# Layer-1 context bias moved from the XW matmul to the residual on GpSimd, with the mask jobs and GpSimd steps re-timed

A Trainium2 kernel in raw Bass, reviewed for correctness before it was run.

## The reference

~~~python
import numpy as np
import jax
import jax.numpy as jnp
def _softmax(x, axis=-1):
    return jax.nn.softmax(x, axis=axis)
def _gelu(x):
    return jax.nn.gelu(x, approximate=True)
def _silu(x):
    return jax.nn.silu(x)
def _sigmoid(x):
    return jax.nn.sigmoid(x)
def _layernorm(x, axis=-1, eps=1e-05):
    m = jnp.mean(x, axis=axis, keepdims=True)
    v = jnp.var(x, axis=axis, keepdims=True)
    return (x - m) / jnp.sqrt(v + eps)
def _scatter_add(tgt, idx, src, axis=0):
    return tgt.at[idx].add(src)
def _segment_sum(src, seg, n):
    return jax.ops.segment_sum(src, seg, n)
kernel_name = 'mk_adj_seq_d2_adj_r2_1f9991'
def setup_inputs(seed: int=0):
    np.random.seed(seed)
    _w = jnp.asarray
    def _rec_inputs():
        import jax
        import jax.numpy as jnp
        _gk = jax.random.key(seed)
        x = 7.22e-05 + 1 * jax.random.normal(jax.random.fold_in(_gk, 1), (16, 512, 256), jnp.float32)
        _a = jax.random.bernoulli(jax.random.fold_in(_gk, 2), 0.0078125, (16, 512, 512))
        _a = jnp.logical_or(_a, jnp.swapaxes(_a, -1, -2))
        _a = jnp.logical_or(_a, jnp.eye(512, dtype=bool))
        adj = _a.astype(jnp.int32)
        return (x, adj)
    x, adj = _rec_inputs()
    def _L0_gnn_setup():
        import jax, jax.numpy as jnp
        import numpy as np
        B, N, E, FF, L = (8, 1024, 256, 128, 2)
        LN_EPS = 1e-05
        SCALE = float(np.sqrt(FF))
        def layer_norm(x, g, b):
            m = jnp.mean(x, axis=-1, keepdims=True)
            v = jnp.mean(jnp.square(x - m), axis=-1, keepdims=True)
            return (x - m) * jax.lax.rsqrt(v + LN_EPS) * g + b
        key = jax.random.key(seed)
        ks = jax.random.split(key, 9)
        s = 0.02
        node_fts = jax.random.normal(ks[0], (B, N, E), jnp.float32)
        rel_edges = jax.random.randint(ks[1], (B, N, N), 0, 2, jnp.int32)
        Wq = jax.random.normal(ks[2], (L, FF, E), jnp.float32) * s
        bq = jnp.zeros((L, FF), jnp.float32)
        Wk = jax.random.normal(ks[3], (L, FF, E), jnp.float32) * s
        bk = jnp.zeros((L, FF), jnp.float32)
        Wc = jax.random.normal(ks[4], (L, E, E), jnp.float32) * s
        ln_g = jnp.ones((L, E), jnp.float32)
        ln_b = jnp.zeros((L, E), jnp.float32)
        return {'node_fts': node_fts, 'rel_edges': rel_edges, 'Wq': Wq, 'bq': bq, 'Wk': Wk, 'bk': bk, 'Wc': Wc, 'ln_g': ln_g, 'ln_b': ln_b}
    _L0_gnn_all = _L0_gnn_setup()
    _L0_gnn_in = {k: v for k, v in _L0_gnn_all.items() if k in ('Wq', 'bq', 'Wk', 'bk', 'Wc', 'ln_g', 'ln_b')}
    del _L0_gnn_all
    def _L1_gnn_setup():
        import jax, jax.numpy as jnp
        import numpy as np
        B, N, D, H = (4, 1024, 256, 8)
        HD = D // H
        EPS = 1e-05
        key = jax.random.key(seed)
        ks = jax.random.split(key, 12)
        x = jax.random.normal(ks[0], (B, N, D), dtype=jnp.float32)
        adj = jax.random.randint(ks[1], (B, N, N), 0, 2, dtype=jnp.int32)
        adj = jnp.maximum(adj, jnp.eye(N, dtype=jnp.int32)[None, :, :])
        s = 1.0 / np.sqrt(D)
        Wq = jax.random.uniform(ks[2], (D, D), jnp.float32, -s, s)
        bq = jnp.zeros((D,), jnp.float32)
        Wk = jax.random.uniform(ks[3], (D, D), jnp.float32, -s, s)
        bk = jnp.zeros((D,), jnp.float32)
        Wv = jax.random.uniform(ks[4], (D, D), jnp.float32, -s, s)
        bv = jnp.zeros((D,), jnp.float32)
        Wo = jax.random.uniform(ks[5], (D, D), jnp.float32, -s, s)
        bo = jnp.zeros((D,), jnp.float32)
        gamma = jnp.ones((D,), jnp.float32)
        beta = jnp.zeros((D,), jnp.float32)
        return {'x': x, 'adj': adj, 'Wq': Wq, 'bq': bq, 'Wk': Wk, 'bk': bk, 'Wv': Wv, 'bv': bv, 'Wo': Wo, 'bo': bo, 'gamma': gamma, 'beta': beta}
    _L1_gnn_all = _L1_gnn_setup()
    _L1_gnn_in = {k: v for k, v in _L1_gnn_all.items() if k in ('Wq', 'bq', 'Wk', 'bk', 'Wv', 'bv', 'Wo', 'bo', 'gamma', 'beta')}
    del _L1_gnn_all
    return {'x': x, 'adj': adj, 'L0_gnn_Wq': _L0_gnn_in['Wq'], 'L0_gnn_bq': _L0_gnn_in['bq'], 'L0_gnn_Wk': _L0_gnn_in['Wk'], 'L0_gnn_bk': _L0_gnn_in['bk'], 'L0_gnn_Wc': _L0_gnn_in['Wc'], 'L0_gnn_ln_g': _L0_gnn_in['ln_g'], 'L0_gnn_ln_b': _L0_gnn_in['ln_b'], 'L1_gnn_Wq': _L1_gnn_in['Wq'], 'L1_gnn_bq': _L1_gnn_in['bq'], 'L1_gnn_Wk': _L1_gnn_in['Wk'], 'L1_gnn_bk': _L1_gnn_in['bk'], 'L1_gnn_Wv': _L1_gnn_in['Wv'], 'L1_gnn_bv': _L1_gnn_in['bv'], 'L1_gnn_Wo': _L1_gnn_in['Wo'], 'L1_gnn_bo': _L1_gnn_in['bo'], 'L1_gnn_gamma': _L1_gnn_in['gamma'], 'L1_gnn_beta': _L1_gnn_in['beta']}
def reference(x, adj, L0_gnn_Wq, L0_gnn_bq, L0_gnn_Wk, L0_gnn_bk, L0_gnn_Wc, L0_gnn_ln_g, L0_gnn_ln_b, L1_gnn_Wq, L1_gnn_bq, L1_gnn_Wk, L1_gnn_bk, L1_gnn_Wv, L1_gnn_bv, L1_gnn_Wo, L1_gnn_bo, L1_gnn_gamma, L1_gnn_beta):
    import jax
    import jax.numpy as jnp
    def _L0_gnn_ref(node_fts, rel_edges, Wq, bq, Wk, bk, Wc, ln_g, ln_b):
        import jax, jax.numpy as jnp
        import numpy as np
        B, N, E, FF, L = (8, 1024, 256, 128, 2)
        LN_EPS = 1e-05
        SCALE = float(np.sqrt(FF))
        def layer_norm(x, g, b):
            m = jnp.mean(x, axis=-1, keepdims=True)
            v = jnp.mean(jnp.square(x - m), axis=-1, keepdims=True)
            return (x - m) * jax.lax.rsqrt(v + LN_EPS) * g + b
        x = node_fts
        mask = rel_edges == 0
        for k in range(L):
            q = jnp.einsum('bnd,fd->bnf', x, Wq[k]) + bq[k]
            kk = jnp.einsum('bnd,fd->bnf', x, Wk[k]) + bk[k]
            scores = jnp.einsum('bof,bif->boi', q, kk) / SCALE
            scores = jnp.where(mask, -10000000000.0, scores)
            attn = jax.nn.softmax(scores, axis=2)
            attn = jnp.where(mask, 0.0, attn)
            ctx = jnp.einsum('boi,bid->bod', attn, x)
            ctx = jnp.einsum('bnd,ed->bne', ctx, Wc[k])
            x = layer_norm(x + ctx, ln_g[k], ln_b[k])
        return x
    def _L1_gnn_ref(x, adj, Wq, bq, Wk, bk, Wv, bv, Wo, bo, gamma, beta):
        import jax, jax.numpy as jnp
        import numpy as np
        B, N, D, H = (4, 1024, 256, 8)
        HD = D // H
        EPS = 1e-05
        b, n, d = x.shape
        scale = 1.0 / np.sqrt(HD).astype(np.float32)
        q = (x @ Wq + bq).reshape(b, n, H, HD)
        k = (x @ Wk + bk).reshape(b, n, H, HD)
        v = (x @ Wv + bv).reshape(b, n, H, HD)
        scores = jnp.einsum('bnhd,bmhd->bhnm', q, k) * scale
        mask = (adj == 0)[:, None, :, :]
        scores = jnp.where(mask, jnp.float32(-jnp.inf), scores)
        attn = jax.nn.softmax(scores, axis=-1)
        h = jnp.einsum('bhnm,bmhd->bnhd', attn, v).reshape(b, n, d)
        h = h @ Wo + bo
        y = h + x
        mu = jnp.mean(y, axis=-1, keepdims=True)
        var = jnp.mean(jnp.square(y - mu), axis=-1, keepdims=True)
        return (y - mu) * jax.lax.rsqrt(var + EPS) * gamma + beta
    x = _L0_gnn_ref(x, adj, L0_gnn_Wq, L0_gnn_bq, L0_gnn_Wk, L0_gnn_bk, L0_gnn_Wc, L0_gnn_ln_g, L0_gnn_ln_b)
    x = _L1_gnn_ref(x, adj, L1_gnn_Wq, L1_gnn_bq, L1_gnn_Wk, L1_gnn_bk, L1_gnn_Wv, L1_gnn_bv, L1_gnn_Wo, L1_gnn_bo, L1_gnn_gamma, L1_gnn_beta)
    return x
_drawn_inputs = setup_inputs
def setup_inputs(seed=0):
    import zlib
    import numpy as np
    out = dict(_drawn_inputs(seed))
    spreads = {'L0_gnn_bq': (0.0, 0.8),
     'L0_gnn_bk': (0.0, 0.8),
     'L0_gnn_ln_g': (1.0, 0.2),
     'L0_gnn_ln_b': (0.0, 0.1),
     'L1_gnn_bq': (0.0, 0.8),
     'L1_gnn_bk': (0.0, 0.8),
     'L1_gnn_bv': (0.0, 0.1),
     'L1_gnn_bo': (0.0, 0.1),
     'L1_gnn_gamma': (1.0, 0.2),
     'L1_gnn_beta': (0.0, 0.1)}
    factors = {'L0_gnn_Wq': 3.66, 'L0_gnn_Wk': 3.491}
    for name, (base, spread) in spreads.items():
        noise = np.random.default_rng([zlib.crc32(name.encode()), seed]).standard_normal(out[name].shape)
        drawn = base * np.exp(spread * noise) if base else spread * noise
        out[name] = jnp.asarray(drawn.astype(out[name].dtype))
    for name, factor in factors.items():
        out[name] = (out[name] * factor).astype(out[name].dtype)
    return out
~~~

## The kernel before

This version passed the check below.

Parts that the change does not touch are left out, as marked.

~~~python
from contextlib import ExitStack
import concourse.bass as bass
from concourse import mybir
P = 128
NB, N, D = 16, 512, 256
F = 128
H, HD = 8, 32
NT = N // P
DC = D // P
LN_EPS = 1e-5
L0_SCALE = float(F) ** -0.5 / 256
L1_SCALE = float(HD) ** -0.5 / 256
MASKED = -1e33
UP = 16.0
NONE_LEFT = 1e28
SUM_FLOOR = 0.5
LOOP_SLOTS = [("H", 3, "i"), ("H", 4, "i"), ("H", 5, "i"), ("L", 0, "i+2"), ("H", 6, "i"), ("H", 7, "i"),
              ("H", 0, "i+1"), ("H", 1, "i+1"), ("H", 2, "i+1"), ("L", 1, "i+2")]
LOOPS = NB - 2
LOOP_TILES = len(LOOP_SLOTS) * NT
TAIL_SLOTS = [("H", h, "i") for h in range(3, 8)] + [("H", h, "i+1") for h in range(8)]
AHEAD = 4
PT_RING = 5
MASKS = 3
SBANKS = 3
LOOP_JOBS = [
# ... lines 27 to 31 left out
    ("XW", (2, 0), "i+2", 0, (8, 10)),
    ("QH", (1, 2), "i+1", 0, (12, 13)),
    ("AV", (0, 1), "i+2", 0, (14, 15, 16, 17)),
    ("V", (0, 2), "i+1", 0, (18, 37)),
    ("QH", (2, 0), "i+1", 1, (19, 21)),
    ("N", None, "i+2", 0, (18,)),
    ("R", None, "i", 1, (22,)),
    ("OG", (1, 2), "i", 1, (22, 24, 26)),
    ("QK", (0, 2), "i+2", 1, (27, 28)),
    ("M", None, "i+3", 0, (29,)),
    ("M", None, "i+3", 1, (32,)),
    ("XW", (1, 0), "i+2", 1, (30, 35)),
    ("WO", (0, 2), "i", 0, (32, 34)),
    ("AV", (1, 2), "i+2", 1, (38, 39, None, None)),
]
PRO_BLOCKS = [
    (3, [("L", 0, 0), ("L", 0, 1)],
     [("X", (0, 1), 0, 0), ("S", None, 0, 0), ("QK", (2, 0), 0, 0), ("XW", (1, 2), 0, 0)],
     [("D", None, 0, 0, (1,)),
      ("QK", (0, 1), 1, 0, (0, 0)),
# ... lines 52 to 83 left out
TAIL_JOBS = [
# ... lines 85 to 100 left out
PRO_TILES = NT * sum(len(slots) for _, slots, _, _ in PRO_BLOCKS)
PROMPT = {("QK", 1, 0, 0), ("QK", 1, 0, 1), ("W", 0, 1, 0), ("AV", 0, 0, 2), ("AV", 0, 0, 3), ("X", 0, 1, 0),
          ("X", 0, 1, 1), ("QK", 0, 1, 0), ("QK", 0, 1, 1), ("AV", 1, 0, 2), ("AV", 1, 0, 3), ("X", 0, 2, 0),
          ("X", 0, 2, 1), ("QH", 0, 0, 0), ("QH", 0, 0, 1)}
PARTS = {"AV": 4, "OG": 3, "R": 1, "N": 1, "S": 1, "B": 1, "Z": 1, "U": 1, "C": 1, "D": 1, "M": 1}
PRO_SLOTS = sum(len(slots) for _, slots, _, _ in PRO_BLOCKS)
LOOP_COPIES = [(), (3,), (3,), (), (3,), (), (1, 3), (3,), (), ()]
PRO_COPIES, TAIL_COPIES = [(3,)] * (PRO_SLOTS - 3) + [(1, 3)] * 3, [(3,)] * 5 + [(1, 3)] * 8
DVE_COPIES = PRO_COPIES + LOOP_COPIES * LOOPS + TAIL_COPIES
def graph_attention(nc, x, adj, l0, l1, out):
    fp32, fp16, bf16, i32 = mybir.dt.float32, mybir.dt.float16, mybir.dt.bfloat16, mybir.dt.int32
    ALU, ACT = mybir.AluOpType, mybir.ActivationFunctionType
    ALONG = mybir.AxisListType.X
# ... lines 114 to 117 left out
    with ctx:
        def sb(name, shape, dt=fp32):
            return ctx.enter_context(nc.sbuf_tensor(name, shape, dt))
        def sem(name):
            return ctx.enter_context(nc.semaphore(name))
        wq0 = sb("wq0", [P, 2, 2, DC, F], fp16)
        wk0 = sb("wk0", [P, 2, 2, DC, F], fp16)
        wc0 = sb("wc0", [P, 2, 2, DC, D], fp16)
        wq1 = sb("wq1", [P, 2, DC, D], fp16)
        wk1 = sb("wk1", [P, 2, DC, D], fp16)
        wv1 = sb("wv1", [P, 2, DC, D], fp16)
        wo1 = sb("wo1", [P, DC, D])
        wo_h = sb("wo_h", [P, 2, DC, D], fp16)
        bq0 = sb("bq0", [P, 2])
        bk0 = sb("bk0", [P, 2])
        bq1 = sb("bq1", [P, DC])
        bk1 = sb("bk1", [P, DC])
        gain_up = sb("gain_up", [P, 2, DC])
        gain_c = sb("gain_c", [P, 2, DC])
        shift_c = sb("shift_c", [P, 2, DC])
        bx1 = sb("bx1", [P, D], fp16)
        mean_64 = sb("mean_64", [P, P], fp16)
        bv1 = sb("bv1", [P, D])
        bv_wide = sb("bv_wide", [P, DC, P])
        gain = sb("gain", [P, 3, D])
        shift = sb("shift", [P, 3, D])
        ident = sb("ident", [P, P])
        minus_half = sb("minus_half", [P, NT])
        x0 = sb("x0", [P, NT, D])
        x1 = sb("x1", [P, NT, D])
        x2 = sb("x2", [P, NT, D])
        adj_t = sb("adj_t", [P, NT, N], i32)
        masks = [sb(f"mask{n}", [P, NT, N], bf16) for n in range(MASKS)]
        xs = sb("xs", [P, 2, DC, NT, P], fp16)
        ys = sb("ys", [P, 2, DC, NT, P], fp16)
        xt = sb("xt", [P, 2, 2, DC, N], fp16)
        qt0 = sb("qt0", [P, 2, N], fp16)
        kt0 = sb("kt0", [P, 2, N], fp16)
        xw = sb("xw", [P, 2, NT, D], fp16)
        pt_l = sb("pt_l", [P, 2, NT, N], fp16)
        y_l = sb("y_l", [P, NT, D])
        xt2 = sb("xt2", [P, 2, DC, N], fp16)
        parts = sb("parts", [P, DC, 4, N], fp16)
        stack = sb("stack", [P, H, 2, N], fp16)
        v1 = sb("v1", [P, 2, NT, D])
        pt_h = sb("pt_h", [P, PT_RING, NT, N])
        rb = sb("rb", [P, N])
        ot = sb("ot", [P, 2, N])
        ot_h = sb("ot_h", [P, 2, 2, N], fp16)
        y_f = sb("y_f", [P, NT, D])
        masked_s = sb("masked_s", [P, 4, N])
        probs = sb("probs", [P, 4, N])
        nm_l = sb("nm_l", [P, 2, NT])
        nm_h = sb("nm_h", [P, H, NT])
        sum_l = sb("sum_l", [P, 2, NT, 2])
        sum_h = sb("sum_h", [P, H, NT])
        some_l = sb("some_l", [P, NT])
        r_l = sb("r_l", [P, NT])
        r_h = sb("r_h", [P, 4, NT])
        r_wide = ot[:, 1].rearrange("p (t h d) -> p t h d", t=NT, h=4)
        stats = {s: sb(f"stats_{s}", [P, NT, 6]) for s in "LF"}
        moments = {s: sb(f"moments_{s}", [P, NT, 3]) for s in "LF"}
        minus_mean = {s: sb(f"minus_mean_{s}", [P, NT]) for s in "LF"}
        var_eps = {s: sb(f"var_eps_{s}", [P, NT]) for s in "LF"}
        rstd = {s: sb(f"rstd_{s}", [P, NT]) for s in "LF"}
        shift_wide = rb[:].rearrange("p (l c n) -> p l c n", l=2, c=DC)
        bo1 = ot[:, 1, 0:D]
# ... lines 185 to 188 left out
        raw, at = {}, 3 * NT * N
        for name, width in (("wq0", 2 * DC * F), ("wk0", 2 * DC * F), ("wc0", 2 * DC * D),
                            ("wq1", DC * D), ("wk1", DC * D), ("wv1", DC * D)):
            raw[name] = raw_flat[:, at:at + width]
            at += width
        ps_s = [ctx.enter_context(nc.psum_tensor(f"ps_s{n}", [P, N], fp32)) for n in range(SBANKS)]
        ps_t = [ctx.enter_context(nc.psum_tensor(f"ps_t{n}", [P, NT, P], fp32)) for n in range(2)]
        ps_j = [ctx.enter_context(nc.psum_tensor(f"ps_j{n}", [P, N], fp32)) for n in range(3)]
        bounce = nc.dram_tensor("bounce", [DC, 4, HD, 4, N], fp16).ap()
        weights_in = sem("weights_in")
        ident_zero, ident_in, half_in = sem("ident_zero"), sem("ident_in"), sem("half_in")
        mean_in, bo_added, bx1_hi = sem("mean_in"), sem("bo_added"), sem("bx1_hi")
        pt_lo_ready, xw_hi = sem("pt_lo_ready"), sem("xw_hi")
        x_in, x1_in, adj1_in = sem("x_in"), sem("x1_in"), sem("adj1_in")
        adj_in = [sem(f"adj_in{h}") for h in range(2)]
        mask_ready = sem("mask_ready")
        scores_done, masked, exps = sem("scores_done"), sem("masked"), sem("exps")
        transposed, copied_act, copied_dve = sem("transposed"), sem("copied_act"), sem("copied_dve")
        done = {j: sem(f"{j}_done") for j in
                ("QK", "AV", "XW", "Q", "K", "V", "O", "RB", "WO")}
        xs_hi, xs_ready, ys_hi, ys_ready = sem("xs_hi"), sem("xs_ready"), sem("ys_hi"), sem("ys_ready")
# ... lines 210 to 213 left out
        biases0_in, biases_in, bias0_ready = sem("biases0_in"), sem("biases_in"), sem("bias0_ready")
        bias_sums, bias_ready = sem("bias_sums"), sem("bias_ready")
        bias_added = sem("bias_added")
        head_sums, head_added, head_bias_ready = sem("head_sums"), sem("head_added"), sem("head_bias_ready")
# ... lines 218 to 241 left out
        FIRST = 2
# ... lines 243 to 245 left out
        N_BIASES_IN = 3
        N_WEIGHTS_IN = 2 + 2 * 3
# ... lines 248 to 253 left out
        def l_buffer(b, l):
            return 1 if isinstance(b, int) and (b, l) == (1, 0) else l
        def sums_buffer(b, l):
            return b if early(b, 2) else l
        def y_of(b, l):
# ... lines 259 to 300 left out
        def in_pairs(b):
            return b < NB - 1
        def early(count, n):
            return isinstance(count, int) and count < n
        def settle(eng):
            eng.sem_inc(waits_passed, 1)
        def program(walk):
# ... lines 308 to 330 left out
        class block:
            def __init__(self, q0, slots, pre=(), jobs=(), last=(), before=False, after=None, at=0, ahead=AHEAD, prev=None):
                self.q0, self.slots, self.before, self.after, self.at = q0, slots, before, after, at
                self.n, self.ahead, self.prev = len(slots) * NT, ahead, prev
# ... lines 335 to 379 left out
        PART_PAIRS = ((0, 0), (0, 1), (1, 0))
# ... lines 381 to 392 left out
        def _(sp):
            def load_adj(b, h):
                if not early(b, 2):
                    sp.wait_ge(mask_ready, 2 * (0 if early(b, 3) else b - 1) + h + 1)
                    settle(sp)
                sp.dma_start(adj_tile(b, h), adj_v[b][:, 2 * h:2 * h + 2]).then_inc(adj_loaded(b, h)[0], 16)
# ... lines 399 to 405 left out
            def load_x(b):
                if not early(b, 2):
                    sp.wait_ge(y_ready["L"], 2 * nth(0 if early(b, 3) else b - 1, 0) + 2)
                    settle(sp)
                sp.dma_start(x_tile(b)[:], x_v[b]).then_inc(x_loaded(b)[0], 16)
            def turn_x(b, l):
                L = nth(b, l)
# ... lines 413 to 459 left out
            for dst, src in ((bq0, l0["bq"]), (bk0, l0["bk"])):
                sp.dma_start(dst[:], src).then_inc(biases0_in, 16)
            load_x(1)
            load_adj(0, 0)
            load_adj(0, 1)
            for dst, src in ((gain_c[:].rearrange("p l c -> p (l c)"), l0["g_c"]),
                             (shift_c[:].rearrange("p l c -> p (l c)"), l0["b_c"])):
                sp.dma_start(dst, src).then_inc(weights1_in, 16)
            load_layer(1, weights1_in)
            for name, src in (("wq1", l1["Wq"]), ("wk1", l1["Wk"]), ("wv1", l1["Wv"])):
                load_raw(name, src, weights1_in)
            turn_x(1, 0)
            for dst, src in ((bq1, l1["bq"]), (bk1, l1["bk"])):
                sp.dma_start(dst[:], src).then_inc(biases_in, 16)
            sp.dma_start(bv1[:], l1["bv"].partition_broadcast(P)).then_inc(biases_in, 16)
            load_adj(1, 0)
# ... lines 476 to 504 left out
            stack_parts(1, i + 1, (q0 + 6) * NT)
            q0 = slots_before(LOOPS)
            turn_x2(LOOPS + 1)
            stack_parts(0, LOOPS + 1, (q0 + 1) * NT)
            stack_parts(1, LOOPS + 1, (q0 + 5) * NT)
            for t in range(NT):
                sp.wait_ge(last_rows, t + 1)
                sp.dma_start(out_v[NB - 1][:, t], y_f[:, t]).then_inc(last_stored, 16)
            sp.wait_ge(last_stored, 16 * NT)
        @blk.gpsimd
        def _(pool):
            pool.memset(ident[:], 1.0).then_inc(ident_zero, 1)
            pool.memset(minus_half[:], -0.5).then_inc(half_in, 1)
            pool.memset(sum_l[:, :, :, 1:2], SUM_FLOOR).then_inc(floors_in, 1)
            for s in "LF":
                pool.memset(moments[s][:, :, 2:3], LN_EPS).then_inc(floors_in, 1)
            pool.memset(mean_64[:], 1.0 / 64).then_inc(mean_in, 1)
            pool.wait_ge(ident_zero, 1)
            pool.affine_select(out=ident[:], in_=ident[:], compare_op=ALU.is_equal, fill=0.0, base=0,
                               pattern=[[-1, P]], channel_multiplier=1).then_inc(ident_in, 1)
            def rstd_of(s, c):
                pool.wait_ge(moments_ready[s], c + 1)
                pool.tensor_tensor(rstd[s][:], var_eps[s][:], minus_half[:], ALU.pow).then_inc(rstd_ready[s], 1)
            def gain_and_shift(s, c, y, norm, dst):
                g = gain[:, norm:norm + 1, :].to_broadcast([P, NT, D])
                h = shift[:, norm:norm + 1, :].to_broadcast([P, NT, D])
                pool.tensor_tensor(dst[:], y[:], g, ALU.mult).then_inc(gained[s], 1)
                pool.wait_ge(gained[s], c + 1)
                if norm == 1 and early(c, 3):
                    pool.wait_ge(shift_ready, 1)
                pool.tensor_tensor(dst[:], dst[:], h, ALU.add).then_inc(ln_done[s], 1)
            def split(src, dst, high, ready, n):
                src = src[:].rearrange("p t (c k) -> p c t k", c=DC)
                pool.tensor_copy(dst[:, 0], src).then_inc(high, 1)
                if ready is not None:
                    pool.wait_ge(high, n + 1)
                    pool.tensor_tensor(dst[:, 1], src, dst[:, 0], ALU.subtract).then_inc(ready, 1)
            def split_x(b):
                pool.wait_ge(*x_loaded(b))
                settle(pool)
                if not early(b, 2):
                    pool.wait_ge(xt_in, 16 * dma_turn(b - 1, 0))
                    settle(pool)
                split(x_tile(b), xs, xs_hi, xs_ready, b - 1)
            def split_y(b, l):
                rstd_of("L", nth(b, l))
                pool.wait_ge(normed["L"], nth(b, l) + 1)
                settle(pool)
                if b == 0:
                    return
                if b > 1:
                    pool.wait_ge(xt2_in, 16 * (b - 1))
                    settle(pool)
                if l == 1:
                    pool.wait_ge(xt_in, 16 * dma_turn(b, 1))
                    settle(pool)
                split(y_of(b, l), ys, ys_hi, ys_ready, dma_turn(b, l) - 1)
            def layer_norm_l0(b, l, dst):
                split_y(b, l)
                gain_and_shift("L", nth(b, l), y_l, l, dst)
            def split_wo():
                pool.tensor_scalar(wo1[:], wo1[:], UP, None, ALU.mult).then_inc(wo_up, 1)
                pool.wait_ge(wo_up, 1)
                pool.tensor_copy(wo_h[:, 0], wo1[:]).then_inc(wo_hi, 1)
                pool.wait_ge(wo_hi, 1)
                pool.tensor_tensor(wo_h[:, 1], wo1[:], wo_h[:, 0], ALU.subtract).then_inc(wo_ready, 1)
            def split_o(b, g):
                pool.wait_ge(ot_ready, FIRST + 2 * b + g + 1)
                settle(pool)
                if not early(b, 1):
                    pool.wait_ge(done["WO"], 2 * b)
                    settle(pool)
                pool.tensor_copy(ot_h[:, 0, g], ot[:, g]).then_inc(ot_hi, 1)
                pool.wait_ge(ot_hi, 2 * b + g + 1)
                pool.tensor_tensor(ot_h[:, 1, g], ot[:, g], ot_h[:, 0, g], ALU.subtract).then_inc(ot_lo, 1)
            def residual(b):
                pool.wait_ge(ln_done["L"], 2 * NB if isinstance(b, int) and b == NB - 1 else 2 * b + 3)
                settle(pool)
                pool.tensor_copy(y_f[:], x2[:]).then_inc(xres_ready, 1)
            def finish(b):
                rstd_of("F", b)
                pool.wait_ge(rstd_ready["F"], b + 1)
                settle(pool)
                for t in range(NT):
                    last = pool.tensor_scalar(y_f[:, t], y_f[:, t], minus_mean["F"][:, t:t + 1],
                                              rstd["F"][:, t:t + 1], ALU.add, ALU.mult)
                last.then_inc(normed["F"], 1)
                pool.wait_ge(normed["F"], b + 1)
                gain_and_shift("F", b, y_f, 2, y_f)
                pool.wait_ge(ln_done["F"], b + 1)
                pool.dma_start(out_v[b], y_f[:]).then_inc(out_stored, 16)
                pool.wait_ge(out_stored, 16 * (b + 1))
            split_x(1)
            pool.wait_ge(weights_in, 16 * N_WEIGHTS_IN)
            split_wo()
            pool.tensor_tensor(shift[:, 1], shift[:, 1], bo1, ALU.add).then_inc(bo_added, 1)
            pool.wait_ge(bo_added, 1)
            layer_norm_l0(0, 0, x1)
            split_y(1, 0)
            split_y(0, 1)
            pool.wait_ge(weights_ready, 3)
            pool.tensor_tensor(y_f[:], y_turn, gain[:, 0:1, :].to_broadcast([P, NT, D]), ALU.mult)\
                .then_inc(gained["L"], 1)
            pool.wait_ge(y_ready["L"], 2 * nth(0, 1) + 2)
            settle(pool)
            pool.wait_ge(gained["L"], nth(1, 0) + 1)
            pool.tensor_tensor(x1[:], y_f[:], shift[:, 0:1, :].to_broadcast([P, NT, D]), ALU.add)\
                .then_inc(ln_done["L"], 1)
            pool.tensor_tensor(x2[:], y_l[:], gain[:, 1:2, :].to_broadcast([P, NT, D]), ALU.mult)\
                .then_inc(gained["L"], 1)
            split_x(2)
            pool.wait_ge(gained["L"], nth(0, 1) + 1)
            pool.wait_ge(shift_ready, 1)
            pool.tensor_tensor(x2[:], x2[:], shift[:, 1:2, :].to_broadcast([P, NT, D]), ALU.add)\
                .then_inc(ln_done["L"], 1)
            for i in range(LOOPS - 1):
                residual(i)
                layer_norm_l0(i + 1, 1, x2)
                split_o(i, 0)
                layer_norm_l0(i + 2, 0, x1)
                split_x(i + 3)
                split_o(i, 1)
                finish(i)
            residual(LOOPS - 1)
            layer_norm_l0(LOOPS, 1, x2)
            split_o(LOOPS - 1, 0)
            layer_norm_l0(LOOPS + 1, 0, x1)
            split_o(LOOPS - 1, 1)
            finish(LOOPS - 1)
            residual(NB - 2)
            layer_norm_l0(NB - 1, 1, x2)
            split_o(NB - 2, 0)
            split_o(NB - 2, 1)
            finish(NB - 2)
            residual(NB - 1)
            rstd_of("F", NB - 1)
        @blk.tensor
        def _(pe):
            def bank(index, occupants):
                for name, b, l, half in occupants:
                    if name == "B":
                        pe.wait_ge(bias_ready, 1)
                    if name == "Z":
                        pe.wait_ge(head_bias_ready, 1)
# ... lines 649 to 669 left out
            def scores(q, r, kind, n, b, pos):
# ... lines 671 to 683 left out
                else:
                    if r == 0 and n % 4 == 0:
                        pe.wait_ge(stacked[n // 4], 16 * 8 * (b + 1))
                    pe.matmul(dst, stack[:, n, 0, r * P:(r + 1) * P], stack[:, n, 1, :],
                              start=True, stop=True).then_inc(scores_done, 1)
            def split_product(dst, lhs, rhs, chunks=DC, more=False):
                terms = [(a, c, e) for e in range(chunks) for a, c in PART_PAIRS]
                for n, (a, c, e) in enumerate(terms):
# ... lines 692 to 704 left out
            def job(name, banks, b, l, half, before, blk_):
                L = nth(b, l)
# ... lines 707 to 766 left out
                if name == "AV":
                    r = half
                    pe.wait_ge(pt_lo_ready, NT * L + r + 1)
                    if r == 0:
                        pe.wait_ge(xw_ready, 2 * L + 2)
                    out_bank = bank(banks[r // 2], before if r % 2 == 0 else ())
                    at = (r % 2) * D
                    last = split_product(out_bank[:, at:at + D], lambda a, t: pt_l[:, a, t, r * P:(r + 1) * P],
                                         lambda a, t: xw[:, a, t], NT)
                    last.then_inc(done["AV"], 1)
                if name == "XW":
                    wait_xt(pe, b, l)
                    out_bank = bank(banks[half], before)
                    if early(L, 1):
                        pe.wait_ge(weights0_ready, 3)
                    if early(b, 1) and l == 1:
                        pe.wait_ge(bias_ready, 1)
                        pe.wait_ge(weights_ready, 2)
                    for t in range(2):
                        at = (2 * half + t) * P
                        last = split_product(out_bank[:, t * D:(t + 1) * D], lambda a, c: xt[:, l_buffer(b, l), a, c, at:at + P],
                                             lambda a, c: wc0[:, a, l, c], more=l == 1)
                        if l == 1:
                            last = pe.matmul(out_bank[:, t * D:(t + 1) * D], mean_64[:], bx1[:],
                                             start=False, stop=True)
                    last.then_inc(done["XW"], 1)
                if name == "QH":
                    wait_xt2(pe, b)
                    if early(b, 1) and half == 0:
                        pe.wait_ge(weights_in, 16 * N_WEIGHTS_IN)
                        pe.wait_ge(weights_ready, 3)
                    out_bank = bank(banks[half], before)
                    w = (wq1, wk1)[half]
                    last = split_product(out_bank[:], lambda a, c: w[:, a, c, l * P:(l + 1) * P],
                                         lambda a, c: xt2[:, a, c])
                    last.then_inc(done["QK"[half]], 1)
                if name == "V":
                    wait_xt2(pe, b)
                    out_bank = bank(banks[half], before)
                    for t in range(2):
                        at = (2 * half + t) * P
                        last = split_product(out_bank[:, t * D:(t + 1) * D],
                                             lambda a, c: xt2[:, a, c, at:at + P], lambda a, c: wv1[:, a, c])
                    last.then_inc(done["V"], 1)
# ... lines 811 to 850 left out
            def walk(b_):
                for j in b_.pre:
                    job(*j, b_)
                for k in range(b_.n):
# ... lines 855 to 857 left out
                            scores(*t)
                        ahead = []
                    transposes(*b_.tile(k), b_.tile(k - 2))
                    for t in ahead:
                        scores(*t)
                    for j in b_.jobs.get(k, ()):
                        job(*j, b_)
            pe.sem_inc(done["RB"], FIRST)
            pe.wait_ge(ident_in, 1)
            pe.wait_ge(mean_in, 1)
            program(walk)
        @blk.scalar
        def _(act):
            def exp(q, r, kind, n, b, pos):
                tile = NT * q + r
                act.wait_ge(masked, tile + 1)
                if not early(tile, 4):
                    act.wait_ge(transposed, tile - 3)
                nm, total = (nm_l, sum_l[:, :, :, 0]) if kind == "L" else (nm_h, sum_h)
                n = sums_buffer(b, n) if kind == "L" else n
                act.activation(probs[:, r], masked_s[:, r], ACT.Exp, bias=nm[:, n, r:r + 1], scale=-1.0,
                               accum_out=total[:, n, r:r + 1]).then_inc(exps, 1)
            def copy_tile(q, r, kind, n, b, pos):
                act.wait_ge(transposed, NT * q + r + 1)
                dst = (pt_l[:, 0] if kind == "L" else pt_of(b, n))[:, :, r * P:(r + 1) * P]
                act.activation(dst, ps_t[r % 2][:], ACT.Copy).then_inc(copied_act, 1)
            def job(name, banks, b, l, half, before, blk_):
                L = nth(b, l)
                if name == "S":
                    act.wait_ge(weights0_in, 16 * N_WEIGHTS0_IN)
                    for full, part, _ in split_weights[0]:
                        act.activation(part(0), full, ACT.Copy, scale=UP).then_inc(weights_hi, 1)
                    act.wait_ge(bias0_ready, 1)
                if name == "W" and half == 0:
# ... lines 892 to 909 left out
                if name == "QK":
                    act.wait_ge(done["QK"], 2 * L + half + 1)
                    dst, bias = q_and_k(b, l)[half], (bq0, bk0)[half]
                    if early(b, 1) and l == 1:
                        act.wait_ge(bias_ready, 1)
                    act.activation(dst[:, 0], bank, ACT.Identity, bias=bias[:, l:l + 1]).then_inc(qk_hi, 1)
                if name == "XW":
                    act.wait_ge(done["XW"], 2 * L + half + 1)
# ... lines 918 to 920 left out
                if name == "V":
                    act.wait_ge(done["V"], 2 * b + half + 1)
                    act.activation(v1[:, b % 2, 2 * half:2 * half + 2].rearrange("p t d -> p (t d)"), bank, ACT.Copy,
                                   scale=1 / UP).then_inc(v_ready, 1)
                if name == "QH":
                    act.wait_ge(done["QK"[half]], DC * b + l + 1)
# ... lines 927 to 947 left out
            def copy_now(b_, k):
                t = b_.tile(k)
# ... lines 950 to 954 left out
        def _(dve):
# ... lines 956 to 971 left out
            def copy_tile(q, r, kind, n, b, pos):
                dve.wait_ge(transposed, NT * q + r + 1)
                dst = (pt_l[:, 0] if kind == "L" else pt_of(b, n))[:, :, r * P:(r + 1) * P]
                dve.tensor_copy(dst, ps_t[r % 2][:]).then_inc(copied_dve, 1)
            def low_tile(q, r, kind, n, b, pos):
                dve.wait_ge(transposed, NT * q + r + 1)
# ... lines 978 to 980 left out
            def statistics(s, c, y, half):
# ... lines 982 to 985 left out
                if half == 1:
# ... lines 987 to 993 left out
                    dve.tensor_reduce(var_eps[s][:], moments[s][:, :, 1:3], ALONG, ALU.add)\
                        .then_inc(moments_ready[s], 1)
            def low_part(dst, full, high, ready):
                dve.tensor_tensor(dst, full, high, ALU.subtract).then_inc(ready, 1)
            def low_weights(n, which=range(3)):
                for m, (full, part, width) in enumerate(split_weights[n]):
# ... lines 1000 to 1013 left out
            def make_mask(b, h):
                dve.wait_ge(*adj_loaded(b, h))
                settle(dve)
                dve.tensor_scalar(masks[b % MASKS][:, 2 * h:2 * h + 2], adj_tile(b, h), 0.0, MASKED, ALU.is_equal,
                                  ALU.mult).then_inc(mask_ready, 1)
            def job(name, banks, b, l, half, before, blk_):
                L = nth(b, l)
                if name == "S":
                    low_weights(0)
                    dve.wait_ge(biases0_in, 16 * N_BIASES0_IN)
                    dve.tensor_scalar(bq0[:, 0:1], bq0[:, 0:1], UP, None, ALU.mult)
                    dve.tensor_scalar(bk0[:, 0:1], bk0[:, 0:1], UP, None, ALU.mult).then_inc(bias0_ready, 1)
                    make_mask(0, 0)
                    make_mask(0, 1)
                if name == "D":
                    dve.wait_ge(weights1_in, 16 * N_WEIGHTS1_IN)
                    dve.tensor_scalar(gain_up[:], gain_c[:], UP, None, ALU.mult).then_inc(scaled, 1)
                    dve.tensor_copy(shift_wide, shift_c[:].unsqueeze(3).to_broadcast([P, 2, DC, P]))\
                        .then_inc(wide_ready, 1)
                if name == "B":
                    dve.wait_ge(bias_sums, 1)
                    wide = ps_j[banks[0]][:]
                    sums = wide[:, D:]
                    dve.tensor_tensor(bq0[:, 1:2], bq0[:, 1:2], sums[:, 0:1], ALU.add)
                    dve.tensor_tensor(bk0[:, 1:2], bk0[:, 1:2], sums[:, 1:2], ALU.add).then_inc(bias_added, 1)
                    dve.wait_ge(bias_added, 1)
                    for bias in (bq0[:, 1:2], bk0[:, 1:2]):
                        dve.tensor_scalar(bias, bias, UP, None, ALU.mult)
                    dve.tensor_scalar(bx1[:], wide[:, 0:D], UP, None, ALU.mult).then_inc(bx1_hi, 1)
                    dve.wait_ge(bx1_hi, 1)
                    lower = slice(P // 2, P)
                    dve.scalar_tensor_tensor(bx1[lower], wide[lower, 0:D], UP, bx1[lower], ALU.mult, ALU.subtract)\
                        .then_inc(bias_ready, 1)
                if name == "Z":
                    dve.wait_ge(biases_in, 16 * N_BIASES_IN)
                    dve.wait_ge(head_sums, 1)
                    sums = ps_j[banks[0]]
                    dve.tensor_tensor(bq1[:], bq1[:], sums[:, 0:2], ALU.add)
                    dve.tensor_tensor(bk1[:], bk1[:], sums[:, 2:4], ALU.add).then_inc(head_added, 1)
                    dve.wait_ge(head_added, 1)
                    dve.tensor_scalar(bq1[:], bq1[:], UP, None, ALU.mult)
                    dve.tensor_scalar(bk1[:], bk1[:], UP, None, ALU.mult).then_inc(head_bias_ready, 1)
                if name == "U":
                    dve.wait_ge(bv_sums, 1)
                    dve.tensor_copy(bv_wide[:], ps_j[banks[0]][:, 0:2].unsqueeze(2).to_broadcast([P, DC, P])).then_inc(bv_ready, 1)
                if name == "C":
                    dve.wait_ge(bv_through, 1)
                    dve.wait_ge(bo_added, 1)
                    dve.scalar_tensor_tensor(shift[:, 1], ps_j[banks[0]][:, 0:D], 1 / UP, shift[:, 1], ALU.mult,
                                             ALU.add).then_inc(shift_ready, 1)
                if name == "W" and half:
                    dve.wait_ge(scaled, 1)
# ... lines 1066 to 1078 left out
                if name == "R":
                    g = l
                    G = 2 * b + g
# ... lines 1082 to 1092 left out
                if name == "QK":
                    dve.wait_ge(qk_hi, 2 * L + half + 1)
                    dst, bias = q_and_k(b, l)[half], (bq0, bk0)[half]
                    dve.scalar_tensor_tensor(dst[:, 1], bank, bias[:, l:l + 1], dst[:, 0],
                                             ALU.add, ALU.subtract).then_inc(qk_ready, 1)
                if name == "XW":
                    dve.wait_ge(xw_hi, 2 * L + half + 1)
                    dve.scalar_tensor_tensor(xw[:, 1, nts], two, 1 / UP, xw[:, 0, nts], ALU.mult,
                                             ALU.subtract).then_inc(xw_ready, 1)
                if name == "AV" and half % 2 == 1:
                    if half == 1:
                        dve.wait_ge(done["AV"], NT * L + 2)
                        dve.wait_ge(exps, NT * (blk_.slot_of("L", l, b) + 1))
                        if early(L, 1):
                            dve.wait_ge(floors_in, 3)
                        dve.tensor_reduce(some_l[:], sum_l[:, sums_buffer(b, l)], ALONG, ALU.max).then_inc(some_ready, 1)
                        dve.wait_ge(some_ready, L + 1)
                        dve.reciprocal(r_l[:], some_l[:]).then_inc(r_l_ready, 1)
                        dve.wait_ge(r_l_ready, L + 1)
                        if (b, l) == (1, 0):
                            dve.wait_ge(bo_added, 1)
                        elif not early(L, 1):
                            dve.wait_ge(gained["L"], 1 if (b, l) == (0, 1) else L)
                        if l == 0:
                            dve.wait_ge(*x_loaded(b))
                        else:
                            dve.wait_ge(ln_done["L"], nth(b, 0) + 1)
                    dve.wait_ge(done["AV"], NT * L + half + 1)
                    src = x1 if l else x_tile(b)
                    for t in range(2):
                        nt = half - 1 + t
                        last = dve.scalar_tensor_tensor(y_of(b, l)[:, nt], ps_j[banks[half // 2]][:, t * D:(t + 1) * D],
                                                        r_l[:, nt:nt + 1], src[:, nt], ALU.mult, ALU.add)
                    last.then_inc(y_ready["L"], 1)
                    statistics("L", L, y_of(b, l), half // 2)
# ... lines 1128 to 1134 left out
                if name == "OG" and half == 2:
                    g = l
                    dve.wait_ge(done["O"], 2 * (2 * b + g + 1))
                    dve.wait_ge(rb_ready, FIRST + 2 * b + g + 1)
                    dve.tensor_tensor(ot[:, g], ps_j[banks[0]][:], rb[:], ALU.mult).then_inc(ot_ready, 1)
                if name == "WO":
                    dve.wait_ge(done["WO"], 2 * b + half + 1)
                    dve.wait_ge(xres_ready, b + 1)
                    dve.scalar_tensor_tensor(y_f[:, nts], two, 1 / UP, y_f[:, nts], ALU.mult,
                                             ALU.add).then_inc(y_ready["F"], 1)
                    statistics("F", b, y_f, half)
            def walk(b_):
                for j in b_.pre:
                    job(*j, b_)
                for k in range(b_.n):
                    for t in b_.tiles_at(k, b_.ahead - 1):
                        mask(*t)
                    t = b_.tile(k)
# ... lines 1153 to 1163 left out
            for t in range(NT):
                dve.scalar_tensor_tensor(y_f[:, t], y_f[:, t], minus_mean["F"][:, t:t + 1], gain[:, 2],
                                         ALU.add, ALU.mult).then_inc(normed["F"], 1)
            dve.wait_ge(rstd_ready["F"], NB)
            for t in range(NT):
                dve.wait_ge(normed["F"], NB - 1 + t + 1)
                dve.scalar_tensor_tensor(y_f[:, t], y_f[:, t], rstd["F"][:, t:t + 1], shift[:, 2],
                                         ALU.mult, ALU.add).then_inc(last_rows, 1)
def kernel(**inputs):
    import numpy as _np
# ... lines 1174 to 1178 left out
    def dram(name, a):
        a = _np.ascontiguousarray(a)
        arrays[name] = a
        return nc.dram_tensor(name, a.shape, _mybir.dt.from_np(a.dtype), kind="ExternalInput").ap()
# ... lines 1183 to 1209 left out
    out = nc.dram_tensor("out_dram", arrays["x_dram"].shape, _mybir.dt.float32, kind="ExternalOutput").ap()
# ... lines 1211 to 1214 left out
~~~

## The change

The constant row that the first layer norm's shift sends through the second `Wc` used to be added inside every layer-1 `XW` product by an extra `mean_64`/`bx1` matmul. Attention weights sum to one in any row with a neighbour, so the same row can be added once to the residual `x1`, times a per-row flag `has_l` that is one with a neighbour and zero without. DVE gets the flag as the minimum of the layer-0 exponent sum and a stored 1.0, and GpSimd adds the product in `add_bx`. This takes matmuls off TensorE; the `M` jobs and GpSimd's `split_o`/`split_x` order move to fit the new work.

~~~diff
--- before.py
+++ after.py
@@ -37,10 +37,10 @@
     ("N", None, "i+2", 0, (18,)),
     ("R", None, "i", 1, (22,)),
     ("OG", (1, 2), "i", 1, (22, 24, 26)),
     ("QK", (0, 2), "i+2", 1, (27, 28)),
-    ("M", None, "i+3", 0, (29,)),
-    ("M", None, "i+3", 1, (32,)),
+    ("M", None, "i+3", 0, (33,)),
+    ("M", None, "i+3", 1, (34,)),
     ("XW", (1, 0), "i+2", 1, (30, 35)),
     ("WO", (0, 2), "i", 0, (32, 34)),
     ("AV", (1, 2), "i+2", 1, (38, 39, None, None)),
 ]
@@ -134,10 +134,9 @@
         bk1 = sb("bk1", [P, DC])
         gain_up = sb("gain_up", [P, 2, DC])
         gain_c = sb("gain_c", [P, 2, DC])
         shift_c = sb("shift_c", [P, 2, DC])
-        bx1 = sb("bx1", [P, D], fp16)
-        mean_64 = sb("mean_64", [P, P], fp16)
+        bx1 = sb("bx1", [P, D])
         bv1 = sb("bv1", [P, D])
         bv_wide = sb("bv_wide", [P, DC, P])
         gain = sb("gain", [P, 3, D])
         shift = sb("shift", [P, 3, D])
@@ -168,11 +167,13 @@
         masked_s = sb("masked_s", [P, 4, N])
         probs = sb("probs", [P, 4, N])
         nm_l = sb("nm_l", [P, 2, NT])
         nm_h = sb("nm_h", [P, H, NT])
-        sum_l = sb("sum_l", [P, 2, NT, 2])
+        sum_l = sb("sum_l", [P, 2, NT, 3])
         sum_h = sb("sum_h", [P, H, NT])
         some_l = sb("some_l", [P, NT])
+        has_l = sb("has_l", [P, 2, NT])
+        zero = sb("zero", [P, 1])
         r_l = sb("r_l", [P, NT])
         r_h = sb("r_h", [P, 4, NT])
         r_wide = ot[:, 1].rearrange("p (t h d) -> p t h d", t=NT, h=4)
         stats = {s: sb(f"stats_{s}", [P, NT, 6]) for s in "LF"}
@@ -196,9 +197,9 @@
         ps_j = [ctx.enter_context(nc.psum_tensor(f"ps_j{n}", [P, N], fp32)) for n in range(3)]
         bounce = nc.dram_tensor("bounce", [DC, 4, HD, 4, N], fp16).ap()
         weights_in = sem("weights_in")
         ident_zero, ident_in, half_in = sem("ident_zero"), sem("ident_in"), sem("half_in")
-        mean_in, bo_added, bx1_hi = sem("mean_in"), sem("bo_added"), sem("bx1_hi")
+        bo_added, shifted, bx_spread = sem("bo_added"), sem("shifted"), sem("bx_spread")
         pt_lo_ready, xw_hi = sem("pt_lo_ready"), sem("xw_hi")
         x_in, x1_in, adj1_in = sem("x_in"), sem("x1_in"), sem("adj1_in")
         adj_in = [sem(f"adj_in{h}") for h in range(2)]
         mask_ready = sem("mask_ready")
@@ -515,11 +516,12 @@
         def _(pool):
             pool.memset(ident[:], 1.0).then_inc(ident_zero, 1)
             pool.memset(minus_half[:], -0.5).then_inc(half_in, 1)
             pool.memset(sum_l[:, :, :, 1:2], SUM_FLOOR).then_inc(floors_in, 1)
+            pool.memset(zero[:], 0.0).then_inc(floors_in, 1)
+            pool.memset(sum_l[:, :, :, 2:3], 1.0).then_inc(floors_in, 1)
             for s in "LF":
                 pool.memset(moments[s][:, :, 2:3], LN_EPS).then_inc(floors_in, 1)
-            pool.memset(mean_64[:], 1.0 / 64).then_inc(mean_in, 1)
             pool.wait_ge(ident_zero, 1)
             pool.affine_select(out=ident[:], in_=ident[:], compare_op=ALU.is_equal, fill=0.0, base=0,
                                pattern=[[-1, P]], channel_multiplier=1).then_inc(ident_in, 1)
             def rstd_of(s, c):
@@ -531,9 +533,9 @@
                 pool.tensor_tensor(dst[:], y[:], g, ALU.mult).then_inc(gained[s], 1)
                 pool.wait_ge(gained[s], c + 1)
                 if norm == 1 and early(c, 3):
                     pool.wait_ge(shift_ready, 1)
-                pool.tensor_tensor(dst[:], dst[:], h, ALU.add).then_inc(ln_done[s], 1)
+                pool.tensor_tensor(dst[:], dst[:], h, ALU.add).then_inc(shifted if norm == 0 else ln_done[s], 1)
             def split(src, dst, high, ready, n):
                 src = src[:].rearrange("p t (c k) -> p c t k", c=DC)
                 pool.tensor_copy(dst[:, 0], src).then_inc(high, 1)
                 if ready is not None:
@@ -558,8 +560,20 @@
                 if l == 1:
                     pool.wait_ge(xt_in, 16 * dma_turn(b, 1))
                     settle(pool)
                 split(y_of(b, l), ys, ys_hi, ys_ready, dma_turn(b, l) - 1)
+            def add_bx(b, dst):
+                if early(b, 1):
+                    pool.wait_ge(bias_ready, 1)
+                    settle(pool)
+                spread = (y_f if early(b, 2) else y_l)[:]
+                for t in range(NT):
+                    last = pool.tensor_scalar(spread[:, t], bx1[:], zero[:], has_l[:, b % 2, t:t + 1], ALU.add, ALU.mult)
+                last.then_inc(bx_spread, 1)
+                pool.wait_ge(bx_spread, b + 1)
+                pool.wait_ge(shifted, b + 1)
+                last = pool.tensor_tensor(dst[:], dst[:], spread, ALU.add)
+                last.then_inc(ln_done["L"], 1)
             def layer_norm_l0(b, l, dst):
                 split_y(b, l)
                 gain_and_shift("L", nth(b, l), y_l, l, dst)
             def split_wo():
@@ -599,8 +613,9 @@
             split_wo()
             pool.tensor_tensor(shift[:, 1], shift[:, 1], bo1, ALU.add).then_inc(bo_added, 1)
             pool.wait_ge(bo_added, 1)
             layer_norm_l0(0, 0, x1)
+            add_bx(0, x1)
             split_y(1, 0)
             split_y(0, 1)
             pool.wait_ge(weights_ready, 3)
             pool.tensor_tensor(y_f[:], y_turn, gain[:, 0:1, :].to_broadcast([P, NT, D]), ALU.mult)\
@@ -608,9 +623,10 @@
             pool.wait_ge(y_ready["L"], 2 * nth(0, 1) + 2)
             settle(pool)
             pool.wait_ge(gained["L"], nth(1, 0) + 1)
             pool.tensor_tensor(x1[:], y_f[:], shift[:, 0:1, :].to_broadcast([P, NT, D]), ALU.add)\
-                .then_inc(ln_done["L"], 1)
+                .then_inc(shifted, 1)
+            add_bx(1, x1)
             pool.tensor_tensor(x2[:], y_l[:], gain[:, 1:2, :].to_broadcast([P, NT, D]), ALU.mult)\
                 .then_inc(gained["L"], 1)
             split_x(2)
             pool.wait_ge(gained["L"], nth(0, 1) + 1)
@@ -621,16 +637,18 @@
                 residual(i)
                 layer_norm_l0(i + 1, 1, x2)
                 split_o(i, 0)
                 layer_norm_l0(i + 2, 0, x1)
+                split_o(i, 1)
                 split_x(i + 3)
-                split_o(i, 1)
+                add_bx(i + 2, x1)
                 finish(i)
             residual(LOOPS - 1)
             layer_norm_l0(LOOPS, 1, x2)
             split_o(LOOPS - 1, 0)
             layer_norm_l0(LOOPS + 1, 0, x1)
             split_o(LOOPS - 1, 1)
+            add_bx(LOOPS + 1, x1)
             finish(LOOPS - 1)
             residual(NB - 2)
             layer_norm_l0(NB - 1, 1, x2)
             split_o(NB - 2, 0)
@@ -779,17 +797,13 @@
                     out_bank = bank(banks[half], before)
                     if early(L, 1):
                         pe.wait_ge(weights0_ready, 3)
                     if early(b, 1) and l == 1:
-                        pe.wait_ge(bias_ready, 1)
                         pe.wait_ge(weights_ready, 2)
                     for t in range(2):
                         at = (2 * half + t) * P
                         last = split_product(out_bank[:, t * D:(t + 1) * D], lambda a, c: xt[:, l_buffer(b, l), a, c, at:at + P],
-                                             lambda a, c: wc0[:, a, l, c], more=l == 1)
-                        if l == 1:
-                            last = pe.matmul(out_bank[:, t * D:(t + 1) * D], mean_64[:], bx1[:],
-                                             start=False, stop=True)
+                                             lambda a, c: wc0[:, a, l, c])
                     last.then_inc(done["XW"], 1)
                 if name == "QH":
                     wait_xt2(pe, b)
                     if early(b, 1) and half == 0:
@@ -863,9 +877,8 @@
                     for j in b_.jobs.get(k, ()):
                         job(*j, b_)
             pe.sem_inc(done["RB"], FIRST)
             pe.wait_ge(ident_in, 1)
-            pe.wait_ge(mean_in, 1)
             program(walk)
         @blk.scalar
         def _(act):
             def exp(q, r, kind, n, b, pos):
@@ -1038,13 +1051,9 @@
                     dve.tensor_tensor(bk0[:, 1:2], bk0[:, 1:2], sums[:, 1:2], ALU.add).then_inc(bias_added, 1)
                     dve.wait_ge(bias_added, 1)
                     for bias in (bq0[:, 1:2], bk0[:, 1:2]):
                         dve.tensor_scalar(bias, bias, UP, None, ALU.mult)
-                    dve.tensor_scalar(bx1[:], wide[:, 0:D], UP, None, ALU.mult).then_inc(bx1_hi, 1)
-                    dve.wait_ge(bx1_hi, 1)
-                    lower = slice(P // 2, P)
-                    dve.scalar_tensor_tensor(bx1[lower], wide[lower, 0:D], UP, bx1[lower], ALU.mult, ALU.subtract)\
-                        .then_inc(bias_ready, 1)
+                    dve.tensor_copy(bx1[:], wide[:, 0:D]).then_inc(bias_ready, 1)
                 if name == "Z":
                     dve.wait_ge(biases_in, 16 * N_BIASES_IN)
                     dve.wait_ge(head_sums, 1)
                     sums = ps_j[banks[0]]
@@ -1103,10 +1112,12 @@
                     if half == 1:
                         dve.wait_ge(done["AV"], NT * L + 2)
                         dve.wait_ge(exps, NT * (blk_.slot_of("L", l, b) + 1))
                         if early(L, 1):
-                            dve.wait_ge(floors_in, 3)
-                        dve.tensor_reduce(some_l[:], sum_l[:, sums_buffer(b, l)], ALONG, ALU.max).then_inc(some_ready, 1)
+                            dve.wait_ge(floors_in, 5)
+                        if l == 0:
+                            dve.tensor_reduce(has_l[:, b % 2], sum_l[:, sums_buffer(b, l), :, 0:3:2], ALONG, ALU.min)
+                        dve.tensor_reduce(some_l[:], sum_l[:, sums_buffer(b, l), :, 0:2], ALONG, ALU.max).then_inc(some_ready, 1)
                         dve.wait_ge(some_ready, L + 1)
                         dve.reciprocal(r_l[:], some_l[:]).then_inc(r_l_ready, 1)
                         dve.wait_ge(r_l_ready, L + 1)
                         if (b, l) == (1, 0):
~~~

## The check

The check is the build for the chip, then a run in the instruction-level simulator with its race detector on. The run must end, and the outputs must be finite and agree with the reference within bounds. The ways it can end:

A. it passes
B. a data race: two accesses to the same memory (SBUF, PSUM or DRAM) that nothing orders, a PSUM bank conflict among them
C. a semaphore race: a wait that different increments can meet, or an increment or clear that is not ordered with a wait and can change what the wait sees
D. deadlock or hang: instructions wait on each other for ever, whether the build finds the cycle, the simulator stops, or the run times out
E. NaN or inf turns up in an output or on the way
F. wrong values: finite, but they differ from the reference by more than the check allows
G. a read of memory that was never written or still holds another tile's data, or an access out of bounds
H. the build refuses the kernel: no space, an operand or instruction that the hardware rules do not allow, or a check of the builder such as low-precision accumulation
I. the chip stops the program with an error

## The review, before the run

**Algebra and scale.** The old `bx1` was `wide * UP` in high and low halves, added to a PSUM that is later scaled by `1 / UP`. The true row is therefore `wide`, which `dve.tensor_copy(bx1[:], wide[:, 0:D])` now keeps in fp32. The row maximum is subtracted, so a row with a neighbour has a sum of at least 1 and `min(sum, 1.0)` is 1. A row with none gives 0. `0:3:2` picks columns 0 and 2, and `0:2` keeps the old floor.

**`ln_done["L"]` counts.** For norm 0 the shift add now increments `shifted`, and `add_bx` increments `ln_done["L"]`. The order stays (0,0)=1, (1,0)=2, (0,1)=3, (1,1)=4, (2,0)=5 and so on. AV(b,1) waits for `nth(b, 0) + 1`: 1, 2, then 2b+1, each met by that batch's `add_bx`. `residual(14)` needs 31, which `add_bx(15)` supplies, and `residual(15)` needs 32. `shifted` and `bx_spread` each reach b+1 at batch b.

**`floors_in`.** There are five increments (floor, `zero`, ones, two moments) and the wait is 5. GpSimd reads `zero` only after `moments_ready`, which DVE reaches only past that wait. `ident_in` is incremented after every memset, so dropping `mean_in` loses no ordering.

**`has_l`.** DVE writes it just before the `some_l` reduce. Its completion reaches GpSimd through `moments_ready` and `normed`. Slot b%2 is rewritten at AV(b+2,0), after DVE has waited on `ln_done` for `add_bx(b)` at AV(b,1).

**`y_l` as scratch, b ≥ 2.** The multiply that reads `y_l` is covered by the `gained` wait. DVE next writes `y_l` at AV(b,1), after the `ln_done` wait that follows the last read of `spread`.

**`y_f` as scratch, b < 2.** This deserves the least trust.
- In `add_bx(1)`, `y_f` is overwritten directly after `x1 = y_f + shift` has read it; the `shifted` wait comes later. It is a same-engine write after read on the same partitions, so each GpSimd core does them in order.
- `add_bx(0)` writes `y_f` earlier than any code did before, ahead of the `weights_ready` wait that preceded its old first write. If hidden code parks batch 1's `x` or anything else there, that is a race. `y_turn` appears to be `ot` (AV(1,0) waits `bo_added`, and `bo1` lies in `ot`) and the raw weights start at three ring slots' worth, so nothing shown uses `y_f` this early.

**Prologue deadlock.** GpSimd now blocks on `bias_ready` before `split_y(1, 0)` supplies rstd(1,0). DVE must run B before QK(0,1), since ACT's QK(0,1) waits `bias_ready`. `PROMPT` lists QK(0,1) ahead of AV(1,0), so N(1,0) most likely follows B. B needs nothing from later GpSimd work.

**Loop deadlock.** `split_o(i,1)` needs OG(i,1) at DVE tile 26. The danger would be SP holding `turn_x(i+3,0)` ahead of `stack_parts(0,i+1)`, which the scores want near tile 20. The SP loop is hidden, but that turn follows `turn_x(i+2,1)`, whose data comes after N at tile 18, while the stack's inputs come at 12–13. `add_bx(i+2)` is wanted only at tile 39. WO at 32 and 34 no longer waits behind `split_x`.

**Mask jobs.** `masks[i%3]` is last read for head 7 of batch i, tiles 20–23, before it is written at 33 and 34. It is next needed in the following trip.

**PSUM and B.** The copy is the last reader of `wide` and carries `bias_ready`, which `bank()` waits on for a "B" occupant. XW(0,1) still waits `weights_ready`.

**Build.** About 300 more bytes per partition on roughly 207,000 of about 212,800 visible. Semaphore count is unchanged. The two-pointer `tensor_scalar` form already exists in `finish`.

Chances: A 74, B 10, C 1, D 6, E 1, F 3, G 1, H 3, I 1.

Forecast: A.

## The result

The version failed with a data race.

~~~text
RaceCondition: Single-core race (core 0)
WRITE(y_f) without proper synchronization with prior op READ(y_f) which is Pool instruction #33, but this WRITE is only synchronized with Pool instructions through #32.
Prior Instruction I-1350 :  PL TensorTensor wait:S[gained_L]>=2 out=[dt.float32@x1_set:[[1024, 128], [1, 1024]]] in=[dt.float32@y_f_set:[[1024, 128], [1, 1024]], dt.float32@shift_set:[[768, 128], [0, 4], [1, 256]]] op=AluOpType.add  update:S[shifted]++1
Current Instruction I-1351 :  PL TensorScalarPtr out=[dt.float32@y_f_set:[[1024, 128], [1, 256]]] in=[dt.float32@bx1_set:[[256, 128], [1, 256]], dt.float32@zero_set:[[1, 128], [1, 1]], dt.float32@has_l_set+4:[[8, 128], [1, 1]]] op0=AluOpType.add reverse0=False op1=AluOpType.mult reverse1=False apply_transpose=False is_tensor_scalar_addr=False is_scalar_tensor_tensor=False is_tensor_tensor_scan=False negate_second_output=False 
~~~

## The repair

A later version passed the same check. Against the failing version:

~~~diff
--- before.py
+++ after.py
@@ -559,24 +559,24 @@
                     settle(pool)
                 if l == 1:
                     pool.wait_ge(xt_in, 16 * dma_turn(b, 1))
                     settle(pool)
                 split(y_of(b, l), ys, ys_hi, ys_ready, dma_turn(b, l) - 1)
             def add_bx(b, dst):
                 if early(b, 1):
                     pool.wait_ge(bias_ready, 1)
                     settle(pool)
+                pool.wait_ge(shifted, b + 1)
                 spread = (y_f if early(b, 2) else y_l)[:]
                 for t in range(NT):
                     last = pool.tensor_scalar(spread[:, t], bx1[:], zero[:], has_l[:, b % 2, t:t + 1], ALU.add, ALU.mult)
                 last.then_inc(bx_spread, 1)
                 pool.wait_ge(bx_spread, b + 1)
-                pool.wait_ge(shifted, b + 1)
                 last = pool.tensor_tensor(dst[:], dst[:], spread, ALU.add)
                 last.then_inc(ln_done["L"], 1)
             def layer_norm_l0(b, l, dst):
                 split_y(b, l)
                 gain_and_shift("L", nth(b, l), y_l, l, dst)
             def split_wo():
                 pool.tensor_scalar(wo1[:], wo1[:], UP, None, ALU.mult).then_inc(wo_up, 1)
                 pool.wait_ge(wo_up, 1)
                 pool.tensor_copy(wo_h[:, 0], wo1[:]).then_inc(wo_hi, 1)
~~~

## Which parts matter

Each of these was run through the same check:

- only the part of the repair at lines 568 to 568 (from `spread = (y_f if early(b, 2) else y_l)[:]`) of the failing version: passed the check
- only the part of the repair at lines 573 to 573 (from `pool.wait_ge(shifted, b + 1)`) of the failing version: failed with a data race, as before

## Why

The fault is in `add_bx(1, x1)`. In the prologue, batch 1 goes through `y_f`, in this order on GpSimd:

1. A multiply writes `y_f` from `y_turn` and increments `gained["L"]`.
2. `pool.wait_ge(gained["L"], nth(1, 0) + 1)` waits for 2.
3. `pool.tensor_tensor(x1[:], y_f[:], shift[:, 0:1, :]...)` reads all of `y_f` and increments `shifted`.
4. `add_bx(1, x1)` picks `spread = (y_f if early(b, 2) else y_l)[:]`, which is `y_f` for b = 1. Its loop writes `spread[:, 0]` at once.
5. Only after that loop come `pool.wait_ge(bx_spread, b + 1)` and `pool.wait_ge(shifted, b + 1)`.

The one wait ahead of the loop is the `bias_ready` wait under `if early(b, 1):`, and 1 is not below 1, so batch 1 skips it. Nothing between steps 3 and 4 waits for the read to complete.

The tool names this pair. The prior instruction waits `S[gained_L]>=2`, reads `y_f_set` and does `S[shifted]++1`, so it is step 3. The current one writes `y_f_set` from offset 0 and reads `has_l_set+4`. A `has_l` row is 2 × 4 elements, so offset 4 is `b % 2` = 1, `t` = 0: the first write of the loop for batch 1. It is ordered with GpSimd "only synchronized with Pool instructions through #32", and the read is #33. The checker did not take program order on GpSimd as ordering this pair.

The other calls do not have the hole. For batch 0, no earlier access to `y_f` is printed. From batch 2 on, the scratch is `y_l`. Its last GpSimd reader is the gain multiply, and `gain_and_shift` already has `pool.wait_ge(gained[s], c + 1)` between that read and anything `add_bx` does. The shift add there reads `dst`, not `y_l`. Only the hand-written batch 1 path lets the shift add itself read the future scratch.

The repair moves `pool.wait_ge(shifted, b + 1)` from below the loop to above `spread = ...`. For b = 1 it waits for 2, the value that step 3's increment gives, since batch 0's shift add gave 1. The write is then issued only after the read has completed.

The runs of parts decide between the two lines. The added wait alone passed. Removing the old wait alone failed as before. The removal therefore does no repairing: with the earlier wait in place the later one is redundant, because GpSimd has already passed the same value. The final `tensor_tensor(dst[:], dst[:], spread, ALU.add)` still comes after a `shifted` wait, so its reading of `x1` stays ordered.

In the checker's terms this is a real cure: it waits on the reader's own completion semaphore rather than hiding the access. Nothing else in the change needed altering for the check: the `M` jobs, the moved `split_o`, the flag `has_l` and the removed matmul all stand in the version that passed.

The evidence does not show what the earlier wait costs in time for batches 2 and up, where `y_l` does not need it. Using a buffer other than `y_f` for batch 1, or waiting only there, was not run.

## On a chip

Harm on a chip looks unlikely here. The Trainium skill's "GPSIMD Engine Reference" says that each core starts the next instruction when it has finished its own share of 16 partitions, and its measured hazard is a read of partitions that another core wrote; here the read and the write touch the same partitions, so each core would read `y_f` before overwriting it. That is an inference from the page, which does not treat a write after a read, and no chip run is shown.

## The review in hindsight

The review stopped at the right place and called it the one that "deserves the least trust". It even saw that "the `shifted` wait comes later". The wrong step is the next one: "It is a same-engine write after read on the same partitions, so each GpSimd core does them in order." That argues about the hardware, while the check runs a race detector, and it was assumed without support that the detector accepts program order on one engine.

The code gave reason for doubt. Dependent GpSimd pairs carry a wait even on the same tile: `pool.wait_ge(wo_up, 1)` in `split_wo`, `pool.wait_ge(high, n + 1)` in `split`, `pool.wait_ge(normed["F"], b + 1)` in `finish`. Those pairs follow a write, but they show that program order alone is not relied on. The review itself closed the `y_l` case by naming a wait: "covered by the `gained` wait". Asking for the same wait in the `y_f` case would have found none: `gained` reaching 2 comes from the multiply before the read, and the `bias_ready` wait is skipped for b = 1.

The second worry in that bullet list, the early write in `add_bx(0)`, was not what the tool reported. Letter B got 10, and the forecast was A.

## What to carry to other kernels

When a buffer becomes scratch, find its last reader on every path, hand-written prologue copies included, and ask for a wait on that reader's completion before the first write. On GpSimd, being on the same engine did not excuse a write after a read from this race detector. A wait on the right semaphore placed after the write does not help: here moving one wait above the loop was enough, and the wait left below it was not. Off TensorE, close each reuse by compute instructions with a quoted wait or an explicit drain, not with an argument about how the engine executes.
